# A change to a kernel

A Trainium2 kernel in raw Bass. Each change is traced through the code before it is run; then its result is given, and at the end why.

## The inputs

The reference program's inputs, by name, type and shape:

~~~text
L0_attn_x: float32 [2, 2048, 256]
L0_attn_rms_w: float32 [256]
L0_attn_Wf_w: float32 [256, 256]
L0_attn_Wf_b: float32 [256]
L0_attn_Wzg_w: float32 [256, 256]
L0_attn_Wz_w: float32 [256, 256]
L0_attn_Wga_w: float32 [256, 256]
L0_attn_Wgb_w: float32 [256, 256]
L0_attn_Wout_w: float32 [256, 256]
L0_attn_Wout_b: float32 [256]
L0_ffn_Wr: float32 [256, 4]
L0_ffn_br: float32 [4]
L0_ffn_Wg: float32 [4, 256, 1024]
L0_ffn_Wu: float32 [4, 256, 1024]
L0_ffn_Wd: float32 [4, 1024, 256]
L1_attn_W_in: float32 [1024, 256]
L1_attn_conv_w: float32 [512, 4]
L1_attn_conv_b: float32 [512]
L1_attn_W_x: float32 [160, 512]
L1_attn_W_dt: float32 [512, 128]
L1_attn_b_dt: float32 [512]
L1_attn_A_log: float32 [512, 16]
L1_attn_D: float32 [512]
L1_attn_W_out: float32 [256, 512]
L1_attn_b_out: float32 [256]
L1_ffn_weight: float32 [256, 256]
L1_ffn_bias: float32 [256]
~~~

## The kernel

This version passes the check below. Parts that the changes do not touch are left out, as marked.

~~~python
# ... lines 1 to 4 stand in the diff
P = 128
B, T, D = 2, 2048, 256
KB = D // P
TILES = B * T // P
TPC = 4
CH = TPC * P
CPB = T // CH
CHUNKS = B * CPB
TPB = T // P
S0 = 256
SB = S0 // P
NE, FF = 4, 1024
FB = FF // P
HALF = FF // 2
SLOTS = TILES + NE - 1
ROWS = SLOTS + 1
FILL = 3
WIDE = D + 2
TOKENS = B * T
XG_BUFS = 8
BW_TILE = 3
POST_BUFS = 4
DI, DS, DR, KC = 512, 16, 128, 4
# ... lines 28 to 34 stand in the diff
F32R = mybir.dt.float32r
BF16 = mybir.dt.bfloat16
I32 = mybir.dt.int32
U32 = mybir.dt.uint32
ALU = mybir.AluOpType
ACT = mybir.ActivationFunctionType
AX_X = mybir.AxisListType.X
PROJ_F, PROJ_ZG, PROJ_Z, PROJ_GA, PROJ_GB = range(5)
# ... lines 43 to 48 stand in the diff
SOFT_STEPS = 2 * DB
AHEAD = 4
POOL_SPREADS = (4, 7, 10, 11)
SPREAD_LEAD = 4
PE_X = (0, 1, 2, 3, 7, 8, 9, 10)
PE_G = (13, 14, 16, 18)
PE_DT = (21, 23, 24, 26)
PE_DL = (28, 33, 37, 41)
PE_BC = (29, 30, 31, 32)
PE_BT = 47
PE_DUT = (49, 50, 53, 54)
PE_Z = (50, 52, 53, 56, 57, 58, 60, 61)
PE_XN = (60, 62)
PE_YF = (20, 32, 35, 37)
PE_OUT = (39, 40, 43, 44, 46, 47, 48, 49)
PE_SKIP = (9, 10, 11, 12)
ACT_X = (5, 6, 12, 18)
# ... lines 66 to 96 left out
for n in (*range(DS - 3, DS), *range(DS - 3)):
    for d in range(DB):
        back = n >= DS - 3
# ... lines 100 to 119 left out
for d in range(DB):
    CLAIMED[f"X{d}"], CLAIMED[f"Z{d}"], CLAIMED[f"DL{d}"] = PE_X[KB * d], PE_Z[KB * d], PE_DL[d]
# ... lines 122 to 146 left out
def build(nc, a, out):
    with ExitStack() as ctx:
        def sem(name):
            return ctx.enter_context(nc.semaphore(name))
        def sb(stack, name, shape, dt=F32):
            return stack.enter_context(nc.sbuf_tensor(name, shape, dt))
        sorted_x = nc.dram_tensor("sorted_x", (ROWS * P, WIDE), F32).ap()
        c_rows = nc.dram_tensor("c_rows", (CHUNKS, DS, CH), F32).ap()
# ... lines 155 to 159 left out
        one = sb(ctx, "one", [P, 1])
# ... lines 161 to 167 left out
        cols1 = sb(ctx, "cols1", [P, DB, KC + 3])
        negA = sb(ctx, "negA", [P, DB, DS])
# ... lines 170 to 197 left out
        xT = sb(l0, "xT", [P, CHUNKS * KB * CH])
        f_sb = sb(l0, "f_sb", [P, SB, CH], BF16)
        z_sb = sb(l0, "z_sb", [P, SB, CH], BF16)
        og_sb = sb(l0, "og_sb", [P, SB, CH], BF16)
        h_sb = sb(l0, "h_sb", [P, SB, CH], BF16)
        gated = sb(l0, "gated", [P, SB, CH], BF16)
        carry0 = sb(l0, "carry0", [P, SB], BF16)
        sg_z = sb(l0, "sg_z", [P, SB, CH])
        sg_a = sb(l0, "sg_a", [P, SB, CH])
# ... lines 207 to 210 left out
        logitsT = rt[0:NE].rearrange("p k t e -> p (k t e)").rearrange("p (u t) -> p u t", t=CH)
# ... lines 212 to 226 left out
        hidT = [t.rearrange("p (f t) -> p f t", t=P) for t in
                (xT[:, 0:KB * CH], sg_a[:].rearrange("p s c -> p (s c)"))]
# ... lines 229 to 231 left out
        l1 = ExitStack()
        xpad = sb(l1, "xpad", [P, DB, KC - 1 + CH])
        halo = [sb(l1, f"halo{b}", [P, DB, KC - 1]) for b in range(B)]
        conv_y = sb(l1, "conv_y", [P, DB, CH])
        xc = sb(l1, "xc", [P, DB, CH])
        delta = [sb(l1, f"delta{b}", [P, DB, CH]) for b in range(B)]
        duT = [sb(l1, f"duT{b}", [P, TPC, DI]) for b in range(B)]
        bT = [sb(l1, f"bT{b}", [P, TPC, DS]) for b in range(B)]
        zy = [sb(l1, f"zy{b}", [P, TPC, DI]) for b in range(B)]
        g_out = [sb(l1, f"g_out{b}", [P, TPC, D]) for b in range(B)]
        carry1 = [sb(l1, f"carry1_{b}", [P, DS, DB]) for b in range(B)]
        xn2T = [sb(l1, f"xn2T{b}", [P, KB, CH]) for b in range(B)]
        x_ld = sb(l1, "x_ld", [P, TPC, D])
        dt_sb, bc_rows = (x_ld[:, 2 * h:2 * h + 2, :].rearrange("p t d -> p (t d)") for h in range(2))
        c_last = sb(l1, "c_last", [P, TPC])
        hst = [sb(l1, f"hst{i}", [P, DB, CH]) for i in range(STATE_BUFS)]
# ... lines 248 to 254 stand in the diff
        l1.close()
        bank = [ctx.enter_context(nc.psum_tensor(f"bank{i}", [P, 512], F32)) for i in range(8)]
        ld_x = [sem(f"ld_x{c}") for c in range(CHUNKS)]
        ld_first = sem("ld_first")
        ld_small = sem("ld_small")
        ld_w0 = sem("ld_w0")
        ld_moe = sem("ld_moe")
        gu_loaded = [sem(f"gu_loaded{i}") for i in range(2)]
        ld_w1 = sem("ld_w1")
        ld_bw = sem("ld_bw")
        zero_set = sem("zero_set")
        pool_passed = sem("pool_passed")
        sp_passed = sem("sp_passed")
        zero_filled = sem("zero_filled")
        v0 = sem("v0")
        set_done = sem("set_done")
# ... lines 271 to 321 left out
        merged = [sem(f"merged{i}") for i in range(2)]
        scan_set = sem("scan_set")
        full = [sem(f"full{i}") for i in range(8)]
        freed = [sem(f"freed{i}") for i in range(8)]
        x_padded = sem("x_padded")
        tap_ready = sem("tap_ready")
        conv_step = sem("conv_step")
        xc_ready = sem("xc_ready")
        z_ready = sem("z_ready")
        skip_added = sem("skip_added")
        soft_step = sem("soft_step")
        soft_ready = sem("soft_ready")
        du_ready = sem("du_ready")
        a_pre = sem("a_pre")
        rstd1_ready = sem("rstd1_ready")
        c_stored = sem("c_stored")
        c_loaded = [sem(f"c_loaded{i}") for i in range(2)]
# ... lines 339 to 344 stand in the diff
        scan_done = sem("scan_done")
        carry_done = sem("carry_done")
        hc_ready = sem("hc_ready")
        y_added = sem("y_added")
        y_gated = sem("y_gated")
        x1_last = sem("x1_last")
        c_turned = sem("c_turned")
        h_turned = sem("h_turned")
        h_scaled = sem("h_scaled")
        y_tile = sem("y_tile")
        y_summed = sem("y_summed")
        tile_turned = sem("tile_turned")
        tile_copied = sem("tile_copied")
        tile_out = sem("tile_out")
        tile_gated = sem("tile_gated")
        tile_done = sem("tile_done")
        stored = sem("stored")
        def place(turn, name):
            return bank[PLACE[turn, name][0]]
        def wait_full(eng, turn, name):
            number, at = PLACE[turn, name]
            eng.wait_ge(full[number], at + 1)
# ... lines 367 to 371 left out
        def is_freed(ins, turn, name):
            ins.then_inc(freed[PLACE[turn, name][0]], 1)
# ... lines 374 to 380 left out
        def _(sp):
# ... lines 382 to 396 left out
            for t, name in ((w_in, "w_in"), (w_x, "w_x"), (w_dt, "w_dt"), (w_out, "w_out"),
                            (cols1, "cols1"), (negA, "a_log")):
# ... lines 399 to 448 left out
            def store_c(c):
                wait_freed(sp, c - 1, "BC")
                sp.dma_start(c_rows[c:c + 1, :, :], bc_rows[P - DS:P, :]).then_inc(c_stored, 16)
            def load_c(q, m):
                sp.wait_ge(c_stored, 16 * q + 16)
                wait_past(sp, hc_ready, DS * q + 2 * m - 2)
                slot = 2 * m % C_BUFS
                src = c_rows[q:q + 1, 2 * m:2 * m + 2, :].broadcast_to([P, 2, CH])
# ... lines 457 to 463 left out
            for q in range(CHUNKS):
                for m in range(DS // 2):
# ... lines 466 to 486 left out
        def _(pool):
# ... lines 488 to 491 left out
            pool.memset(one[:], 1.0).then_inc(set_done, 1)
# ... lines 493 to 553 left out
            def make_du(t, d):
                pool.wait_ge(xc_ready, DB * (t + 1) + (DB if t >= 0 else d + 1))
                wait_freed(pool, t, f"DL{d}")
                pool.tensor_tensor(du[:, d, :], delta[(t + 1) % B][:, d, :], xc[:, d, :], ALU.mult).then_inc(du_ready, 1)
            def residual(q):
# ... lines 559 to 561 left out
                pool.dma_start(g_out[q % B][:], x1_xn_t[:, tiles, 0:D], accum_op=ALU.add).then_inc(res_added, 16)
            def merge(q, n):
                g, k = DS * q + n, MERGE_NO[q, n]
                pool.wait_ge(hc_ready, g + 1)
                pool.dma_start(hst[g % STATE_BUFS][:], hst[(g - 1) % STATE_BUFS][:],
                               accum_op=ALU.add).then_inc(merged[k % 2], 16)
            def spread_du(q, n):
                wait_past(pool, dbu_full, unit(q, DB * (n - DBU_BUFS) + DB))
                wait_freed(pool, q - 1, "DUT3")
                if q == 0:
                    wait_freed(pool, -1, "BT")
                at = DS * q + n
                for i in range(TPC):
                    pool.tensor_scalar(dbuT[at % DBU_BUFS][:, i, :], duT[q % B][:, i, :], bT[q % B][:, i, n:n + 1],
                                       1.0, ALU.mult, ALU.mult).then_inc(dbuT_pool, 1)
            for d in range(DB - 1):
                make_du(-1, d)
            for q in range(CHUNKS):
                for n in range(DS):
                    g = DS * q + n
                    h = hst[g % STATE_BUFS]
                    if g == CHUNKS * DS - 1:
# ... lines 584 to 593 stand in the diff
                        merge(q, n)
                    for d in range(DB):
                        if q + 1 < CHUNKS and POOL_DU[d] == n:
                            make_du(q, d)
                    if n + SPREAD_LEAD in pool_spreads(q):
                        spread_du(q, n + SPREAD_LEAD)
                    if q >= 1 and n == POOL_RES:
                        residual(q - 1)
        @block.scalar
        def _(act):
            def turn_inputs(c, u):
                for k in range(KB):
                    at = (c * KB + k) * CH
                    act.wait_ge(xr_turned, KB * c + k + 1)
                    act.copy(xT[:, at:at + CH], bank[2 * u + k][:]).then_inc(xrT_ready, 1)
            def copy_logits(c, u):
                act.wait_ge(logits_made, c + 1)
# ... lines 611 to 613 left out
            for c in range(1, CHUNKS):
                turn_inputs(c, c % 2)
                copy_logits(c - 1, (c - 1) % 2)
                if c == CHUNKS // 2 + 1:
                    act.wait_ge(ld_w0, 32)
                    act.wait_ge(ld_small, 16 * 4)
                    for k in range(KB):
                        act.activation(w0[:, :, k, :], w0[:, :, k, :], ACT.Copy,
                                       scale=cols0[:, k, 0:1]).then_inc(w0_scaled, 1)
            copy_logits(CHUNKS - 1, (CHUNKS - 1) % 2)
            def mixer(c):
                for s in range(SB):
# ... lines 626 to 628 left out
                    act.activation(f_sb[:, s, :], bank[2 + PROJ_F][:], ACT.Sigmoid,
                                   bias=cols0[:, s, 1:2]).then_inc(sig_ready, 1)
# ... lines 631 to 635 left out
            act.activation(rt[:, 2], rt[:, 1], ACT.Exp).then_inc(exp_ready, 1)
# ... lines 637 to 650 left out
            act.activation(negA[:], negA[:], ACT.Exp).then_inc(a_pre, 1)
            act.wait_ge(a_pre, 1)
            act.mul(negA[:], negA[:], -1.0).then_inc(a_pre, 1)
            def silu_out(j):
# ... lines 655 to 657 left out
                act.activation(ye[:, j % 2, :], bank[7][:, 0:D], ACT.Silu,
                               scale=xg[:, j % XG_BUFS, D:D + 1]).then_inc(ye_ready, 1)
# ... lines 660 to 677 left out
            def x_half(t, d):
                step = X_STEPS * (t + 1) + d
                b = (t + 1) % B
                wait_full(act, t, f"X{d}")
                if d == 0:
                    act.copy(xpad[:, :, 0:KC - 1], halo[b][:]).then_inc(x_padded, 1)
                act.copy(xpad[:, d, KC - 1:], place(t, f"X{d}")[:]).then_inc(x_padded, 1)
                act.wait_ge(x_padded, step + 2)
                act.activation(tap[:, d, :], xpad[:, d, 0:CH], ACT.Copy, scale=cols1[:, d, 0:1]).then_inc(tap_ready, 1)
                if d == DB - 1:
                    act.copy(halo[b][:], xpad[:, :, CH:CH + KC - 1]).then_inc(x_padded, 1)
            def silu_conv(t, d):
                wait_past(act, skip_added, t + 1)
                wait_freed(act, t, f"X{d}")
                act.activation(xc[:, d, :], conv_y[:, d, :], ACT.Silu, bias=cols1[:, d, KC:KC + 1]).then_inc(xc_ready, 1)
            def silu_gate(t, h):
                wait_full(act, t, f"G{h}")
                wait_past(act, stored, 16 * (t - 1))
                is_freed(act.activation(g_out[t % B][:, 2 * h:2 * h + 2, :], place(t, f"G{h}")[:], ACT.Silu), t, f"G{h}")
            def silu_z(t):
                wait_freed(act, t - 1, "Z3")
                act.activation(zy[t % B][:], zy[t % B][:], ACT.Silu).then_inc(z_ready, 1)
            def turn_y(t, d):
                wait_full(act, t, f"YF{d}")
# ... lines 702 to 723 stand in the diff
                                  place(t, f"DUT{d}")[:].rearrange("p (t d) -> p t d", d=P)), t, f"DUT{d}")
            def slot(q, u):
                if q + 1 < CHUNKS:
                    if u in ACT_X:
                        x_half(q, ACT_X.index(u))
                    if u in ACT_SOFT:
                        softplus(q, ACT_SOFT.index(u))
                    if u in ACT_DUT:
                        turn_du(q, ACT_DUT.index(u))
                if u == ACT_SILU:
                    for h in range(2):
                        silu_gate(q, h)
                    if q + 1 < CHUNKS:
                        for d in range(DB):
                            silu_conv(q, d)
                    silu_z(q)
                    act.preload_act_table_set("natural_log_exp_and_others")
# ... lines 741 to 743 left out
            def spread_du(q, p):
                n, i = divmod(p, TPC)
                if n in pool_spreads(q):
                    return
                if p == 0:
                    wait_freed(act, q - 1, "DUT3")
                    if q == 0:
                        wait_freed(act, -1, "BT")
                if i == 0:
                    wait_past(act, dbu_full, unit(q, DB * (n - DBU_BUFS) + DB))
                act.activation(dbuT[(DS * q + n) % DBU_BUFS][:, i, :], duT[q % B][:, i, :], ACT.Copy,
                               scale=bT[q % B][:, i, n:n + 1]).then_inc(dbuT_act, 1)
            def decay(q, u):
                n, d = divmod(u, DB)
                if q == 0 and n == 0:
                    wait_freed(act, -1, f"DL{d}")
                elif u == 0:
                    wait_freed(act, q - 1, "DL3")
                at = unit(q, u)
# ... lines 763 to 786 stand in the diff
            turn_du(-1, 2)
            decay(0, 1)
            turn_du(-1, 3)
            for p in range(TPC - FIRST_PIECES):
                spread_du(0, p)
            for q in range(CHUNKS):
                for u in range(UNITS):
                    if q > 0 or u > 1:
                        decay(q, u)
                    if u + AHEAD < UNITS:
                        if q > 0 or u + AHEAD >= TPC:
                            spread_du(q, u + AHEAD)
                    elif q + 1 < CHUNKS:
                        spread_du(q + 1, u + AHEAD - UNITS)
                    slot(q, u)
            act.wait_ge(c_turned, 1)
            for i in range(TPC):
                act.wait_ge(h_turned, i + 1)
                act.activation(zy[(CHUNKS - 2) % B][:, i, :], bank[LAST_TURNED[i]][:], ACT.Copy,
                               scale=c_last[:, i:i + 1]).then_inc(h_scaled, 1)
# ... lines 807 to 811 left out
        def _(v):
# ... lines 813 to 821 left out
            def statistics(i):
# ... lines 823 to 828 left out
                then(v.tensor_tensor(mean, me, mo, ALU.add))
# ... lines 830 to 832 left out
                then(v.tensor_tensor(sq, qe, qo, ALU.add))
                then(v.scalar_tensor_tensor(var, sq, 1.0 / D, diff, ALU.mult, ALU.add))
                v.tensor_scalar(tmp0[:, 0, part], var, EPS, None, ALU.add)
                v.tensor_scalar(tmp0[:, 1, part], var, 1.0 + EPS, EPS * EPS, ALU.mult, ALU.add).then_inc(stats_ready, 1)
# ... lines 837 to 864 left out
            for k in range(PARTS - 1):
                part = bias_b[0:PARTS, :, 0, :]
                then(v.tensor_copy(part, biases))
                then(v.scalar_tensor_tensor(biases, part, taken[:, k:k + 1], biases, ALU.mult, ALU.add))
# ... lines 869 to 887 left out
            then(v.tensor_tensor(logits, logits, per_expert(br), ALU.add))
# ... lines 889 to 895 left out
            then(v.tensor_reduce(rs[:, 2, :], ex, AX_X, ALU.add))
# ... lines 897 to 901 left out
            for e in range(NE):
                then(v.tensor_tensor_scan(cum[:, :, e], rs[:, 3, :], tot[:, :, e], 0.0, ALU.mult, ALU.add))
            def place_rows():
# ... lines 905 to 909 left out
                then(v.tensor_reduce(nt, cmp, AX_X, ALU.add))
                then(v.tensor_tensor_scan(end, rs[:, 3, 0:NE], nt, 0.0, ALU.mult, ALU.add))
                then(v.tensor_tensor(start, end, nt, ALU.subtract))
                then(v.tensor_tensor(cum, cum, tot, ALU.subtract))
                then(v.tensor_tensor(cum, cum, rank_ps, ALU.add))
                then(v.scalar_tensor_tensor(cum, per_expert(start), float(P), cum, ALU.mult, ALU.add))
                then(v.tensor_tensor(cum, cum, oh, ALU.mult))
                then(v.tensor_reduce(rs[:, 7, :], cum, AX_X, ALU.add))
# ... lines 918 to 923 left out
                then(v.tensor_reduce(eidf[:, :, NE - 1], ef, AX_X, ALU.add))
                v.tensor_copy(eid[:], eidf[:, :, NE - 1]).then_inc(eid_ready, 1)
            def mixer(c, b):
# ... lines 927 to 944 left out
                for s in range(SB):
# ... lines 946 to 955 left out
                    w2 = chain(v.tensor_tensor_scan(h_sb[:, s, :], f_sb[:, s, :], z_sb[:, s, :],
                                                    carry0[:, s:s + 1], ALU.mult, ALU.add))
                    v.wait_ge(v_l0, w2)
                    chain(v.tensor_copy(carry0[:, s:s + 1], h_sb[:, s, CH - 1:CH]))
# ... lines 960 to 971 left out
                for h in range(2):
# ... lines 973 to 975 left out
                    v.tensor_tensor(mix_st[:, 2 * h:2 * h + 2, :],
                                    bank[7 - h][:].rearrange("p (t d) -> p t d", d=D),
                                    xn_st[:, 2 * h:2 * h + 2, 0:D], ALU.add).then_inc(mix_added, 1)
# ... lines 979 to 995 left out
            def residual(j):
# ... lines 997 to 1004 left out
                v.tensor_tensor(x1_e, x1_e, xm_in[:, u, 0:D], ALU.add).then_inc(x1_made, 1)
# ... lines 1006 to 1010 left out
                v.tensor_scalar(mv_e[:, u, 2:3], mv_e[:, u, 1:2], EPS, None, ALU.add).then_inc(var_ready, 1)
# ... lines 1012 to 1016 left out
            def binary_weights():
                v.wait_ge(ld_bw, 16)
                then(v.tensor_reduce(bw_a[:], bw_w, AX_X, ALU.add, apply_absolute_value=True))
                then(v.tensor_scalar(bw_a[:], bw_a[:], 1.0 / D, None, ALU.mult))
                then(v.tensor_scalar(bw_t[:], bw_w, 0.0, None, ALU.is_ge))
                then(v.tensor_scalar(bw_t[:], bw_t[:], 2.0, -1.0, ALU.mult, ALU.add))
# ... lines 1023 to 1025 left out
                v.tensor_tensor(bw_t[:], bw_t[:], bw_w, ALU.add).then_inc(bw_ready, 1)
            hidden(0, 0)
            hidden(0, 1)
            binary_weights()
            for j in range(1, SLOTS):
                hidden(j, 0)
                hidden(j, 1)
                residual(j - 1)
                if j >= 2:
                    normed_row(j - 2)
            normed_row(SLOTS - 2)
            residual(SLOTS - 1)
            normed_row(SLOTS - 1)
            v.wait_ge(bw_ready, 1)
            v.sem_inc(layer0_done, 1)
            v.wait_ge(layer0_done, 5)
            for b in range(B):
                v.memset(carry1[b][:], 0.0).then_inc(scan_set, 1)
# ... lines 1044 to 1050 stand in the diff
            def conv(t, d, part):
                M, step = place(t, f"X{d}"), 2 * DB * (t + 1) + 2 * d
                if part == 0:
                    v.wait_ge(tap_ready, DB * (t + 1) + d + 1)
                    v.scalar_tensor_tensor(M[:], M[:], cols1[:, d, KC - 1:KC], tap[:, d, :], ALU.mult,
                                           ALU.add).then_inc(conv_step, 1)
                if part == 1:
                    v.wait_ge(conv_step, step + 1)
                    v.scalar_tensor_tensor(M[:], xpad[:, d, 1:1 + CH], cols1[:, d, 1:2], M[:], ALU.mult,
                                           ALU.add).then_inc(conv_step, 1)
                if part == 2:
                    v.wait_ge(conv_step, step + 2)
                    is_freed(v.scalar_tensor_tensor(conv_y[:, d, :], xpad[:, d, 2:2 + CH], cols1[:, d, 2:3], M[:],
                                                    ALU.mult, ALU.add), t, f"X{d}")
            def gate_y(q, i):
                v.wait_ge(y_added, ADDED[q, DS - 1, DB - 1])
                v.wait_ge(z_ready, q + 1)
# ... lines 1068 to 1075 stand in the diff
            def z_part(t, i):
                wait_full(v, t, f"Z{i}")
                is_freed(v.tensor_copy(zy[(t + 1) % B][:, i, :], place(t, f"Z{i}")[:]), t, f"Z{i}")
            def dt_rows(t):
                wait_full(v, t, "DT")
                is_freed(v.tensor_copy(dt_sb, place(t, "DT")[:]), t, "DT")
            def bc(t):
                wait_full(v, t, "BC")
                wait_past(v, c_stored, 16 * (t + 1))
                is_freed(v.tensor_copy(bc_rows, place(t, "BC")[:]), t, "BC")
            def turn_b(t):
                wait_full(v, t, "BT")
                rows = place(t, "BT")[:].rearrange("p (t n) -> p t n", n=P)
                if t == CHUNKS - 2:
                    v.tensor_copy(c_last[:], rows[:, :, P - 1]).then_inc(c_turned, 1)
                is_freed(v.tensor_copy(bT[(t + 1) % B][:], rows[:, :, P - 2 * DS:P - DS]), t, "BT")
            def result(t, h):
                g = g_out[(t - 1) % B][:, 2 * h:2 * h + 2, :]
                wait_full(v, t, f"OUT{h}")
# ... lines 1095 to 1100 stand in the diff
                        conv(q, *divmod(DVE_CONV.index(u), KC - 1))
                    if u == DVE_DT:
                        dt_rows(q)
                    if u in DVE_DELTA:
                        make_delta(q, DVE_DELTA.index(u))
                    if u == DVE_BC:
                        bc(q)
                    if u == DVE_BT:
                        turn_b(q)
                    if u in DVE_Z:
                        z_part(q, DVE_Z.index(u))
                if q >= 1:
                    if u in DVE_GATE:
                        gate_y(q - 1, DVE_GATE.index(u))
                    results = DVE_RESULT if q + 1 < CHUNKS else LAST_RESULT
                    if u in results:
# ... lines 1117 to 1128 stand in the diff
            z_part(-1, 0)
            z_part(-1, 1)
# ... lines 1131 to 1141 stand in the diff
            turn_b(-1)
            z_part(-1, 3)
            wait_freed(v, -1, "DUT3")
            wait_freed(v, -1, "BT")
            for i in range(TPC - FIRST_PIECES, TPC):
                first_piece(i)
            for q in range(CHUNKS):
# ... lines 1149 to 1154 stand in the diff
                    v.wait_ge(dA_ready, at + 1)
                    held = divmod(DS * q + n - STATE_BUFS, DS)
                    if held[0] >= 0 and held[1] in merges(held[0]).values():
                        k = MERGE_NO[held[0], held[1] + 1]
                        v.wait_ge(merged[k % 2], 16 * (k // 2 + 1))
                    elif held[0] >= 0:
                        v.wait_ge(y_added, ADDED[(*held, d)])
                    v.tensor_tensor_scan(h[:, d, :], dA[:, at % DA_BUFS, :], bank[4 + u % 2][:],
                                         carry1[q % B][:, n, d:d + 1], ALU.mult, ALU.add).then_inc(scan_done, 1)
                    slot(q, u)
            def sum_tile(i):
                z, h = zy[(CHUNKS - 1) % B][:, i, :], bank[LAST_TURNED[i]]
                v.wait_ge(h_scaled, i + 1)
                v.wait_ge(y_tile, i + 1)
                v.tensor_tensor(h[:], bank[i][:], zy[(CHUNKS - 2) % B][:, i, :], ALU.add).then_inc(y_summed, 1)
                v.wait_ge(y_summed, i + 1)
                v.tensor_tensor(z, h[:], z, ALU.mult).then_inc(y_gated, 1)
            def tile_result(i):
# ... lines 1173 to 1176 left out
                v.tensor_tensor(g, g, x_ld[:, i, :], ALU.add).then_inc(tile_done, 1)
            v.wait_ge(z_ready, CHUNKS)
            v.wait_ge(hc_ready, CHUNKS * DS - 1)
# ... lines 1180 to 1186 left out
        def _(pe):
# ... lines 1188 to 1200 left out
            def logits(c, u):
                pe.wait_ge(xrT_ready, KB * c + KB)
                wait_past(pe, logits_copied, c - 1)
                for k in range(KB):
                    at = (c * KB + k) * CH
                    ins = pe.matmul(bank[4 + u][0:NE, :], w_r[:, k, :], xT[:, at:at + CH], start=(k == 0),
# ... lines 1207 to 1234 left out
            def project(c, s, w):
# ... lines 1236 to 1245 left out
                for k in range(KB):
                    ins = pe.matmul(bank[2 + w][:], w0[:, w, k, s * P:(s + 1) * P],
                                    xT[:, bass.ds((c * KB + k) * CH, CH)], start=(k == 0), stop=(k == KB - 1))
# ... lines 1249 to 1336 left out
            for i in range(IDLE_PRODUCTS):
                pe.matmul(bank[0][:], w_in[:, 0, 0:P], w_in[:, 0, 0:CH], start=True, stop=True)
# ... lines 1339 to 1343 left out
            def turn_xn2(t, k):
                pe.wait_ge(xn2_in, 16 * (t + 2))
                M = claim(t, f"XN{k}")
                for i in range(TPC):
                    ins = pe.transpose(M[:, i * P:(i + 1) * P], x_ld[:, i, k * P:(k + 1) * P], ident[:])
                is_full(ins, t, f"XN{k}")
            def x_half(t, d, k):
                if d == 0 and k == 0:
                    wait_freed(pe, t - 1, "XN1")
                M = claim(t, f"X{d}") if k == 0 else place(t, f"X{d}")
                ins = pe.matmul(M[:], w_in[:, k, d * P:(d + 1) * P], xn2T[(t + 1) % B][:, k, :], start=(k == 0),
# ... lines 1355 to 1357 left out
            def z_part(t, i, k):
                M = claim(t, f"Z{i}") if k == 0 else place(t, f"Z{i}")
                ins = pe.matmul(M[:], xn2T[(t + 1) % B][:, k, i * P:(i + 1) * P], w_in[:, k, DI:2 * DI], start=(k == 0),
# ... lines 1361 to 1363 left out
            def gate_half(t, h, i):
                M = claim(t, f"G{h}") if i == 0 else place(t, f"G{h}")
                o, r = M[:, i * D:(i + 1) * D], (2 * h + i) * P
                if i == 0:
                    pe.matmul(M[:], ones_b[:], bias_b[:, B_GATE].rearrange("p h d -> p (h d)"), start=True, stop=False)
# ... lines 1369 to 1373 left out
            def turn_y(t, d):
                if d == 0:
                    pe.wait_ge(y_gated, TPC * t)
                M = claim(t, f"YF{d}")
                for i in range(TPC):
                    ins = pe.transpose(M[:, i * P:(i + 1) * P], zy[(t - 1) % B][:, i, d * P:(d + 1) * P], ident[:])
                is_full(ins, t, f"YF{d}")
            def low_rank(t, name, lo, n, d):
# ... lines 1382 to 1385 left out
                M = claim(t, name) if d == 0 else place(t, name)
                ins = pe.matmul(M[0:n, :], w_x[:, d, lo:lo + n], xc[:, d, :], start=(d == 0), stop=(d == DB - 1))
                if d == DB - 1:
                    is_full(ins, t, name)
            def dt(t, d):
                if d == 0:
                    wait_freed(pe, t, "DT")
                M = claim(t, f"DL{d}")
                is_full(pe.matmul(M[:], w_dt[:, d * P:(d + 1) * P], dt_sb, start=True, stop=True), t, f"DL{d}")
            def turn_b(t):
                wait_freed(pe, t, "BC")
                M = claim(t, "BT")
                for i in range(TPC):
                    ins = pe.transpose(M[:, i * P:(i + 1) * P], bc_rows[:, i * P:(i + 1) * P], ident[:])
                is_full(ins, t, "BT")
            def turn_du(t, d):
# ... lines 1402 to 1405 left out
                M = claim(t, f"DUT{d}")
                for i in range(TPC):
                    ins = pe.transpose(M[:, i * P:(i + 1) * P], du[:, d, i * P:(i + 1) * P], ident[:])
                is_full(ins, t, f"DUT{d}")
            def out_proj(t, h, part):
                i, half = divmod(part, 2)
                if h == 0 and part == 0:
                    wait_freed(pe, t, "YF3")
                M = claim(t, f"OUT{h}") if part == 0 else place(t, f"OUT{h}")
                o, r = M[:, i * D:(i + 1) * D], (2 * h + i) * P
                if part == 0:
                    pe.matmul(M[:], ones_b[:], bias_b[:, B_OUT].rearrange("p h d -> p (h d)"), start=True, stop=False)
# ... lines 1418 to 1422 left out
            def slot(q, u):
                if q + 1 < CHUNKS and u in PE_X:
                    x_half(q, *divmod(PE_X.index(u), KB))
                if u in PE_G:
                    gate_half(q, *divmod(PE_G.index(u), 2))
# ... lines 1428 to 1437 left out
                if q >= 1 and u in outs:
                    out_proj(q, *divmod(outs.index(u), TPC))
# ... lines 1440 to 1443 left out
                if q + 1 < CHUNKS and u in PE_Z:
                    z_part(q, *divmod(PE_Z.index(u), KB))
                if q + 2 < CHUNKS and u in PE_XN:
                    turn_xn2(q, PE_XN.index(u))
            def spread(q, u):
                n, d = divmod(u, DB)
# ... lines 1450 to 1452 left out
                elif d == 0:
                    made = sum(k not in on_pool for k in range(n + 1))
                    pe.wait_ge(dbuT_act, TPC * (DS - len(POOL_SPREADS)) * q + TPC * made - FIRST_PIECES)
                    if q == 0 and n == 0:
                        pe.wait_ge(dbuT_first, FIRST_PIECES)
                wait_past(pe, scan_done, unit(q, u - 1))
                for i in range(TPC):
                    ins = pe.transpose(bank[4 + u % 2][:, i * P:(i + 1) * P],
                                       dbuT[(DS * q + n) % DBU_BUFS][:, i, d * P:(d + 1) * P], ident[:])
                ins.then_inc(dbu_full, 1)
            def add_skip(q, i):
                wait_past(pe, y_gated, TPC * (q - 1) + i + 1 if q else 0)
                for d in range(DB):
                    ins = pe.matmul(bank[i][:, d * P:(d + 1) * P], xc[:, d, i * P:(i + 1) * P], diag_d[:, d, :],
                                    start=(d == 0), stop=False)
                if i == TPC - 1:
                    ins.then_inc(skip_added, 1)
            def add_up(q, n, d):
                if n in merges(q):
                    k = MERGE_NO[q, n]
                    pe.wait_ge(merged[k % 2], 16 * (k // 2 + 1))
                pe.wait_ge(hc_ready, DS * q + n + 1)
                for i in range(TPC):
                    ins = pe.matmul(bank[i][:, d * P:(d + 1) * P],
# ... lines 1477 to 1483 stand in the diff
                    M = claim(-2, f"XN{k}") if half == 0 else place(-2, f"XN{k}")
                    for i in range(half * TPC // 2, (half + 1) * TPC // 2):
                        ins = pe.transpose(M[:, i * P:(i + 1) * P], x_ld[:, i, k * P:(k + 1) * P], ident[:])
                    if half == 1:
                        is_full(ins, -2, f"XN{k}")
            for d in range(DB):
                for k in range(KB):
                    x_half(-1, d, k)
            for i in range(2):
                for k in range(KB):
                    z_part(-1, i, k)
            for d in range(2):
                low_rank(-1, "DT", 0, DR, d)
            for k in range(KB):
                turn_xn2(-1, k)
            for d in range(2, DB):
                low_rank(-1, "DT", 0, DR, d)
# ... lines 1501 to 1530 left out
            def turn_last(i, d):
                last = hst[(DS * CHUNKS - 1) % STATE_BUFS]
                return pe.transpose(bank[LAST_TURNED[i]][:, d * P:(d + 1) * P], last[:, d, i * P:(i + 1) * P], ident[:])
            def add_tile(n, i):
                pe.wait_ge(hc_ready, DS * (CHUNKS - 1) + n + 1)
                for d in range(DB):
                    ins = pe.matmul(bank[i][:, d * P:(d + 1) * P],
                                    hst[(DS * (CHUNKS - 1) + n) % STATE_BUFS][:, d, i * P:(i + 1) * P],
# ... lines 1539 to 1542 left out
            last_scan = unit(CHUNKS - 1, DB * (DS - 1))
            for d in range(DB - 1):
                pe.wait_ge(scan_done, last_scan + d + 1)
# ... lines 1546 to 1549 left out
            add_tile(DS - 2, 0)
            pe.wait_ge(scan_done, last_scan + DB)
# ... lines 1552 to 1556 left out
            for i in range(1, TPC):
                add_tile(DS - 2, i)
# ... lines 1559 to 1578 left out
def kernel(L0_attn_x, L0_attn_rms_w, L0_attn_Wf_w, L0_attn_Wf_b, L0_attn_Wzg_w, L0_attn_Wz_w, L0_attn_Wga_w,
# ... lines 1580 to 1582 left out
    import numpy as np
    import concourse.bacc as bacc
    from concourse.bass_utils import run_bass_kernel_spmd
# ... lines 1586 to 1595 left out
    arrays = {
# ... lines 1597 to 1612 left out
        "cols1": np.concatenate([rows(L1_attn_conv_w)] + [rows(c)[:, :, None] for c in
# ... lines 1614 to 1628 left out
~~~

## The check

Each version is built for the chip and then run in the instruction-level simulator with its race detector on. The run must end, and the outputs must be finite and agree with the reference within bounds. A version can fail by a data race, a semaphore race, a deadlock, NaN or inf, wrong values, a read of memory that it has not written, or a refusal by the build. The simulator fills memory that was never written with NaN and refuses most reads of bytes that still belong to an earlier tile.

## Change 1, to the kernel above

~~~diff
--- before.py
+++ after.py
@@ -1,4 +1,3 @@
-import math
 from contextlib import ExitStack
 import concourse.bass as bass
 from concourse import mybir
@@ -28,7 +27,6 @@
 DB = DI // P
 XR = DR + 2 * DS
 EPS = 1e-5
-CAP = 16.0
 PARTS = 3
 B_MIX, B_GATE, B_OUT = range(3)
 F32 = mybir.dt.float32
@@ -43,6 +41,7 @@
 UNITS = DS * DB
 STATE_BUFS = 5
 C_BUFS = 4
+CARRY_AT = 1
 DBU_BUFS = 3
 DA_BUFS = 8
 X_STEPS = DB + 2
@@ -248,7 +247,6 @@
         c_bc = sb(l1, "c_bc", [P, C_BUFS, CH])
         dbuT = [sb(l1, f"dbuT{i}", [P, TPC, DI]) for i in range(DBU_BUFS)]
         dA = sb(l1, "dA", [P, DA_BUFS, CH])
-        cap_dt = sb(l1, "cap_dt", [P, DB])
         diag_d = sb(l1, "diag_d", [P, DB, P])
         soft = du = xpad[:, :, KC - 1:]
         tap = y_fin = conv_y
@@ -339,6 +337,7 @@
         dA_ready = sem("dA_ready")
         dbuT_act = sem("dbuT_act")
         dbuT_first = sem("dbuT_first")
+        relu_ready = sem("relu_ready")
         du_last = sem("du_last")
         dbuT_pool = sem("dbuT_pool")
         dbu_full = sem("dbu_full")
@@ -584,10 +583,8 @@
                         break
                     pool.wait_ge(scan_done, unit(q, DB * n + DB))
                     if q < CHUNKS - B:
-                        pool.tensor_copy(carry1[q % B][:, n, :], h[:, :, CH - 1]).then_inc(carry_done, 1)
+                        pool.wait_ge(carry_done, g + 1)
                     pool.wait_ge(c_loaded[n // 2 % 2], 64 * q + 16 * (n // 4 + 1))
-                    if q < CHUNKS - B:
-                        pool.wait_ge(carry_done, g + 1)
                     c = c_bc[:, n % C_BUFS, :].unsqueeze(1).broadcast_to([P, DB, CH])
                     pool.tensor_tensor(h[:], h[:], c, ALU.mult).then_inc(hc_ready, 1)
                     if n in merges(q):
@@ -702,22 +699,15 @@
                 if d == 0 and t + 1 < CHUNKS:
                     act.wait_ge(xc_ready, DB * (t + 1) + DB)
                 is_freed(act.copy(y_fin[:, d, :], place(t, f"YF{d}")[:]), t, f"YF{d}")
-            def below_cap(t, d):
+            def softplus(t, d):
+                M, step = place(t, f"DL{d}"), SOFT_STEPS * (t + 1) + 2 * d
                 wait_full(act, t, f"DL{d}")
-                act.activation(soft[:, d, :], place(t, f"DL{d}")[:], ACT.Relu, bias=cap_dt[:, d:d + 1],
-                               scale=-1.0).then_inc(soft_step, 1)
-            def exp_capped(d, step):
-                act.wait_ge(soft_step, step)
+                act.activation(soft[:, d, :], M[:], ACT.Abs, bias=cols1[:, d, KC + 1:KC + 2]).then_inc(soft_step, 1)
+                act.activation(M[:], M[:], ACT.Relu, bias=cols1[:, d, KC + 1:KC + 2])
+                act.wait_ge(soft_step, step + 1)
                 act.activation(soft[:, d, :], soft[:, d, :], ACT.Exp, scale=-1.0).then_inc(soft_step, 1)
-            def ln_capped(d, step):
-                act.wait_ge(soft_step, step)
-                act.activation(soft[:, d, :], soft[:, d, :], ACT.Ln, bias=one[:],
-                               scale=math.exp(CAP)).then_inc(soft_ready, 1)
-            def softplus(t, d):
-                step = SOFT_STEPS * (t + 1) + 2 * d
-                below_cap(t, d)
-                exp_capped(d, step + 1)
-                ln_capped(d, step + 2)
+                act.wait_ge(soft_step, step + 2)
+                act.activation(soft[:, d, :], soft[:, d, :], ACT.Ln, bias=one[:]).then_inc(soft_ready, 1)
             def turn_du(t, d):
                 wait_full(act, t, f"DUT{d}")
                 is_freed(act.copy(duT[(t + 1) % B][:, :, d * P:(d + 1) * P],
@@ -763,24 +753,34 @@
                 wait_past(act, scan_done, at - DA_BUFS + 1)
                 act.activation(dA[:, at % DA_BUFS, :], delta[q % B][:, d, :], ACT.Exp,
                                scale=negA[:, d, n:n + 1]).then_inc(dA_ready, 1)
-            act.wait_ge(scan_set, 4)
+            act.wait_ge(scan_set, 3)
             for d in range(DB):
                 x_half(-1, d)
             for d in range(DB):
                 silu_conv(-1, d)
             act.preload_act_table_set("natural_log_exp_and_others")
-            below_cap(-1, 0)
-            below_cap(-1, 1)
-            exp_capped(0, 1)
-            below_cap(-1, 2)
-            exp_capped(1, 2)
-            ln_capped(0, 3)
-            below_cap(-1, 3)
-            exp_capped(2, 4)
-            ln_capped(1, 5)
-            exp_capped(3, 6)
-            ln_capped(2, 7)
-            ln_capped(3, 8)
+            def first_abs(d):
+                wait_full(act, -1, f"DL{d}")
+                act.activation(soft[:, d, :], place(-1, f"DL{d}")[:], ACT.Abs,
+                               bias=cols1[:, d, KC + 1:KC + 2]).then_inc(soft_step, 1)
+            def first_exp(d, step):
+                act.wait_ge(soft_step, step)
+                act.activation(soft[:, d, :], soft[:, d, :], ACT.Exp, scale=-1.0).then_inc(soft_step, 1)
+            def first_ln(d, step):
+                act.wait_ge(soft_step, step)
+                act.activation(soft[:, d, :], soft[:, d, :], ACT.Ln, bias=one[:]).then_inc(soft_ready, 1)
+            first_abs(0)
+            first_abs(1)
+            first_exp(0, 1)
+            first_abs(2)
+            first_exp(1, 2)
+            first_ln(0, 3)
+            first_abs(3)
+            first_exp(2, 4)
+            first_ln(1, 5)
+            first_exp(3, 6)
+            first_ln(2, 7)
+            first_ln(3, 8)
             turn_du(-1, 0)
             decay(0, 0)
             turn_du(-1, 1)
@@ -1044,7 +1044,6 @@
             for b in range(B):
                 ins = v.memset(halo[b][:], 0.0)
             ins.then_inc(scan_set, 1)
-            v.tensor_scalar(cap_dt[:], cols1[:, :, KC + 1], -1.0, CAP, ALU.mult, ALU.add).then_inc(scan_set, 1)
             for d in range(DB):
                 v.tensor_scalar(diag_d[:, d, :], ident[:], cols1[:, d, KC + 2:KC + 3], None,
                                 ALU.mult).then_inc(scan_set, 1)
@@ -1068,8 +1067,8 @@
                 v.tensor_tensor(zy[q % B][:, i, :], bank[i][:], zy[q % B][:, i, :], ALU.mult).then_inc(y_gated, 1)
             def make_delta(t, d):
                 v.wait_ge(soft_ready, DB * (t + 1) + d + 1)
-                is_freed(v.scalar_tensor_tensor(delta[(t + 1) % B][:, d, :], place(t, f"DL{d}")[:],
-                                                cols1[:, d, KC + 1:KC + 2], soft[:, d, :], ALU.add, ALU.max), t, f"DL{d}")
+                is_freed(v.tensor_tensor(delta[(t + 1) % B][:, d, :], place(t, f"DL{d}")[:], soft[:, d, :], ALU.add),
+                         t, f"DL{d}")
             def turn_xn2(t, k):
                 wait_full(v, t, f"XN{k}")
                 is_freed(v.tensor_copy(xn2T[t % B][:, k, :], place(t, f"XN{k}")[:]), t, f"XN{k}")
@@ -1095,6 +1094,10 @@
                 wait_freed(v, t - 1, "G1")
                 is_freed(v.tensor_tensor(g, place(t, f"OUT{h}")[:].rearrange("p (t d) -> p t d", d=D), g, ALU.mult),
                          t, f"OUT{h}")
+            def keep_carry(g):
+                q, n = divmod(g, DS)
+                v.wait_ge(scan_done, DB * g + DB)
+                v.tensor_copy(carry1[q % B][:, n, :], hst[g % STATE_BUFS][:, :, CH - 1]).then_inc(carry_done, 1)
             def slot(q, u):
                 if q + 1 < CHUNKS:
                     if u in DVE_CONV:
@@ -1117,12 +1120,19 @@
                         result(q, results.index(u))
                 if q + 2 < CHUNKS and u in DVE_XN:
                     turn_xn2(q, DVE_XN.index(u))
-            v.wait_ge(scan_set, 8)
+            v.wait_ge(scan_set, 7)
             for k in range(KB):
                 turn_xn2(-2, k)
             for d in range(DB):
                 for part in range(KC - 1):
                     conv(-1, d, part)
+            def first_relu(d, step):
+                M = place(-1, f"DL{d}")
+                v.wait_ge(soft_step, step)
+                v.tensor_scalar(M[:], M[:], cols1[:, d, KC + 1:KC + 2], 0.0, ALU.add, ALU.max).then_inc(relu_ready, 1)
+            def first_delta(d):
+                v.wait_ge(relu_ready, d + 1)
+                make_delta(-1, d)
             def first_piece(i):
                 v.tensor_scalar(dbuT[0][:, i, :], duT[0][:, i, :], bT[0][:, i, 0:1], None,
                                 ALU.mult).then_inc(dbuT_first, 1)
@@ -1131,11 +1141,15 @@
             dt_rows(-1)
             for k in range(KB):
                 turn_xn2(-1, k)
-            make_delta(-1, 0)
-            make_delta(-1, 1)
+            first_relu(0, 1)
+            first_relu(1, 2)
+            first_relu(2, 4)
+            first_delta(0)
+            first_relu(3, 6)
+            first_delta(1)
             bc(-1)
-            make_delta(-1, 2)
-            make_delta(-1, 3)
+            first_delta(2)
+            first_delta(3)
             wait_freed(v, -1, "DL3")
             v.tensor_tensor(du[:, DB - 1, :], delta[0][:, DB - 1, :], xc[:, DB - 1, :], ALU.mult).then_inc(du_last, 1)
             z_part(-1, 2)
@@ -1149,6 +1163,8 @@
                 if q > 1:
                     v.wait_ge(carry_done, DS * (q - 1))
                 for u in range(UNITS):
+                    if u % DB == CARRY_AT and (q or u > DB) and DS * q + u // DB <= DS * (CHUNKS - B):
+                        keep_carry(DS * q + u // DB - 1)
                     n, d = divmod(u, DB)
                     h, at = hst[(DS * q + n) % STATE_BUFS], unit(q, u)
                     v.wait_ge(dbu_full, at + 1)
@@ -1477,7 +1493,7 @@
                                     hst[(DS * q + n) % STATE_BUFS][:, d, i * P:(i + 1) * P], ident[:],
                                     is_transpose=True, start=False, stop=(n == DS - 1 and d == DB - 1))
                 ins.then_inc(y_added, 1)
-            pe.wait_ge(scan_set, 8)
+            pe.wait_ge(scan_set, 7)
             for half in range(2):
                 pe.wait_ge(xn2_first[half], 16)
                 for k in range(KB):
~~~

### Trace

1. The diff in order.
   - `import math`, `CAP`, `cap_dt` go. `CARRY_AT = 1` and semaphore `relu_ready` come.
   - Pool loses its `tensor_copy` into `carry1`. Its wait on `carry_done` moves before the `c_loaded` wait.
   - ACT `softplus` becomes Abs into `soft`, Relu in place in the DL bank, Exp, Ln. The first chunk uses `first_abs`, `first_exp`, `first_ln`.
   - `scan_set` thresholds drop: ACT 4 to 3, Vector and PE 8 to 7.
   - `make_delta` becomes a two-tensor add of the DL bank and `soft`.
   - `keep_carry(g)` on Vector writes `carry1` and increments `carry_done`.
   - `first_relu` and `first_delta` on Vector serve chunk -1.

2. `scan_set` counts. The increments left are two `carry1` memsets (1, 2), the last halo memset (3), and four `diag_d` writes (4 to 7). ACT needs the halos and waits for 3. The old fourth increment came from `cap_dt`, which ACT no longer reads. PE and Vector wait for 7, the full sum. One engine makes all of them in queue order, so 3 means halo. The counts agree.

3. Is `cols1` loaded for ACT? The loads' waits are left out. The `scan_set` increments still come after `v.wait_ge(layer0_done, 5)`, and the lower threshold takes away only the `cap_dt` write from what ACT is ordered behind.

4. `soft_step` for chunk -1. ACT order: abs0 makes 1, abs1 2, exp0 (waits 1) 3, abs2 4, exp1 (waits 2) 5, ln0 (waits 3), abs3 6, exp2 (waits 4) 7, ln1 (waits 5), exp3 (waits 6) 8, ln2 (waits 7), ln3 (waits 8). Each wait names the producer of the data it reads. Total 8 equals `SOFT_STEPS`, so chunk 0 starts at step 8.

5. `first_relu` waits: (0,1), (1,2), (2,4), (3,6) are the numbers of abs0, abs1, abs2, abs3. Abs is ACT's only access to that bank while it holds DL in chunk -1, so Vector rewrites the bank only after ACT has finished reading it. `first_delta(d)` waits `relu_ready >= d + 1`, and relus are issued in order 0, 1, 2, 3. `make_delta` then waits `soft_ready >= d + 1`. Both operands are complete.

6. Could the first chunk's new Vector order deadlock? `first_relu(2, 4)` precedes `first_delta(0)`, so DL2 must become full without DL0 freed. In the old ACT order `below_cap(-1, 2)` already came before `ln_capped(0, 3)`, and DL0 was freed only after that Ln, so DL2 was already independent of DL0's release. DL3 might reuse DL0's bank. `first_relu(3, 6)` comes after `first_delta(0)`, so that works. `bc(-1)` keeps its place after delta 1, which already required cap3 and hence DL3. No new circle appears.

7. Steady `softplus(t, d)`: step = 8(t+1)+2d. For t=0, d=0: Abs makes 9, Exp waits 9 and makes 10, Ln waits 10. For t=6, d=3: step 62, Abs 63, Exp 64. Right at both ends.

8. The Relu carries no increment. Can Vector's add read an unfinished bank? Relu is queued before Exp and Ln. The Trainium skill gives ScalarE a strict FIFO queue and engine-attached increments that fire on completion. Ln must also sit through Exp's completion, and Exp is behind Relu, so `soft_ready` comes after Relu. The code uses the same form elsewhere: only the last halo memset signals.

9. Abs reads M and the next ACT instruction writes M without a wait. Both stream on one FIFO engine, element by element in the same order, so on the chip the later write at an element likely follows the earlier read. Relu reads M as PE left it, which `wait_full` covers. Relu reads nothing Abs writes.

10. Values: relu(x+b) + ln(1 + exp(-|x+b|)) is softplus. `bias` is applied before the function, and Exp has scale -1. In `first_relu`, add then max 0 gives the same Relu. Abs and Relu are filler functions that the Trainium skill puts in every table set, so the preloaded set holds them. ACT and Vector write fp32 to PSUM, which is legal, and `make_delta` has one PSUM input.

11. `soft` shares bytes with `xpad` and `du`. Abs writes at the same place as the old Relu, behind the same `wait_full`. `make_du` waits for DL to be freed, after the add has read `soft`. `first_relu` touches only the bank.

12. `keep_carry` trips, with CHUNKS = 8, DS = 16, UNITS = 64. For q=0, u=1 is skipped by `u > DB`; u=5 keeps g=0; u=61 keeps g=14. For q=1, u=1 keeps g=15. The limit `DS * q + u // DB <= 96` last holds at q=6, u=1, which keeps g=95. So g runs 0 to 95 once each, exactly q < 6, and `carry_done` ends at 96.

13. Does it wait for the scan it copies? g=0 waits `scan_done` 4, and units 0 to 4 have been issued. g=95 waits 384, and unit 384 was issued just before. The waits name earlier instructions of the same queue, so they end.

14. Readers of the carry. Scan of q reads `carry1[q % B]` from q-2. At q=2 Vector waits 16, and g=15 was issued at q=1, u=1. At q=7 it waits 96, issued at q=6, u=1. Overwrite of `carry1[q%B][:, n]` follows the scans of that n through `scan_done`. Memset bytes serve q=0 and 1.

15. Pool multiplies `hst` in place. It now waits `carry_done >= g + 1`; only Vector increments, in g order, so the copy of g is complete before `h` is scaled. Merges into `hst[g]` come after `hc_ready`, later still.

16. Does the delay close a cycle? `hc_ready` of g now needs Vector to reach unit 4(g+1)+1, hence to have scanned unit 4(g+1). That scan waits for state g-4 to be added, or merged through g-3, both earlier on Pool. It also needs PE to spread that unit. If PE added state n before spreading the next state's first unit, PE would hang. PE's main loop is left out. The printed `back = n >= DS - 3` shows the last three states handled in the next chunk, a lag of about three states.

17. Another path: PE's `turn_du` at `PE_DUT` 49 to 54 needs Pool's `make_du`. An iteration n now needs unit 4n+4, one unit more. `POOL_DU` is left out; the DL times 28 to 41 leave room. The gate of chunk q-1 needs state 15 scaled, now possible once Vector passes q, u=1; `PE_SKIP` at 9 to 12 puts the gates well later.

18. The printed counts all close. The riskiest access is Pool's in-place scaling against Vector's carry copy, closed by `pool.wait_ge(carry_done, g + 1)`; the unsignalled Relu comes next, closed by Ln behind it on ACT. What remains is a hang through the left-out PE order, which looks unlikely. The forecast is a pass.

Verdict before the run: it passes the check (chance of passing: 83 in 100).

### Result

The version passed the check. It also gave the right result on a Trainium2 chip.

## Why change 1 passed

A near version failed with a data race:

~~~text
RaceCondition: Single-core race (core 0)
WRITE(hst0) without proper synchronization with prior op READ(hst0) which is Pool instruction #163, but this WRITE is only synchronized with Pool instructions through #162.
Prior Instruction I-1433 :  PL TensorCopy wait:S[scan_done]>=4 out=[dt.float32@carry1_0_set:[[64, 128], [1, 4]]] in=[dt.float32@hst0_set+511:[[2048, 128], [512, 4]]]  update:S[carry_done]++1
Current Instruction I-1435 :  PL TensorTensor wait:S[c_loaded0]>=16 out=[dt.float32@hst0_set:[[2048, 128], [1, 2048]]] in=[dt.float32@hst0_set:[[2048, 128], [1, 2048]], dt.float32@c_bc_set:[[2048, 128], [0, 4], [1, 512]]] op=AluOpType.mult  update:S[hc_ready]++1
~~~

From that version to this one (the hunks that bear on the fault; 13 others are left out):

~~~diff
--- before.py
+++ after.py
@@ -44,4 +42,5 @@
 STATE_BUFS = 5
 C_BUFS = 4
+CARRY_AT = 1
 DBU_BUFS = 3
 DA_BUFS = 8
@@ -585,5 +584,5 @@
                     pool.wait_ge(scan_done, unit(q, DB * n + DB))
                     if q < CHUNKS - B:
-                        pool.tensor_copy(carry1[q % B][:, n, :], h[:, :, CH - 1]).then_inc(carry_done, 1)
+                        pool.wait_ge(carry_done, g + 1)
                     pool.wait_ge(c_loaded[n // 2 % 2], 64 * q + 16 * (n // 4 + 1))
                     c = c_bc[:, n % C_BUFS, :].unsqueeze(1).broadcast_to([P, DB, CH])
@@ -1094,4 +1095,8 @@
                 is_freed(v.tensor_tensor(g, place(t, f"OUT{h}")[:].rearrange("p (t d) -> p t d", d=D), g, ALU.mult),
                          t, f"OUT{h}")
+            def keep_carry(g):
+                q, n = divmod(g, DS)
+                v.wait_ge(scan_done, DB * g + DB)
+                v.tensor_copy(carry1[q % B][:, n, :], hst[g % STATE_BUFS][:, :, CH - 1]).then_inc(carry_done, 1)
             def slot(q, u):
                 if q + 1 < CHUNKS:
@@ -1148,4 +1164,6 @@
                     v.wait_ge(carry_done, DS * (q - 1))
                 for u in range(UNITS):
+                    if u % DB == CARRY_AT and (q or u > DB) and DS * q + u // DB <= DS * (CHUNKS - B):
+                        keep_carry(DS * q + u // DB - 1)
                     n, d = divmod(u, DB)
                     h, at = hst[(DS * q + n) % STATE_BUFS], unit(q, u)
~~~

The easiest place to break was the end of each state. Pool multiplies `hst` in place with `pool.tensor_tensor(h[:], h[:], c, ALU.mult)`, while the last column of that state must first be copied into `carry1`.

In the near version Pool made that copy itself, and no wait on `carry_done` stood between the copy and the multiply. The message names exactly that pair. I-1433 reads `hst0`; I-1435 writes `hst0`, synchronized with Pool only through #162, while the copy is #163. The deciding rule is the message's: issue order on Pool alone does not order a read before a later write. The Trainium skill likewise says that consecutive Pool instructions are no barrier between Q7 cores. Both operands here start at the same partition, so harm on the chip from the near version is unproved (not run).

This version moves the copy to Vector as `keep_carry`, whose increment follows the copy. `pool.wait_ge(carry_done, g + 1)` now stands before the multiply. Only Vector increments `carry_done`, once for each g from 0 to 95 in order, so the count g + 1 means that copy g is complete. The version before the change was protected by the same wait after its own copy. `v.wait_ge(scan_done, DB * g + DB)` orders the copy behind the four scans that write the state.

The trace in hindsight. Steps 12, 13 and 15 decided it; step 15 names the wait that the near version lacked, and their counts recompute: g from 0 to 95, `carry_done` ending at 96, the last wait at 384. Step 16 is false in "both earlier on Pool": a plain held state waits on `y_added`, which PE's `add_up` increments; only the merge is issued by Pool. Step 16's three-state lag, step 17's `POOL_DU` and gate timing, and step 6's bank reuse rested on left-out lines or a guess. Step 17's use of `PE_SKIP` does not hold: `add_skip` waits on `y_gated`, so the skips come after the gates and do not show that the gates come later than u=1. The pass settles the hang doubts for this build, and shows that the checker accepted the unsignalled Relu and the Abs-then-Relu pair of steps 8 and 9. The chip run gave the right result.

To carry over. When a copy out of a buffer is followed by an in-place Pool rewrite of that buffer, check that Pool waits for the copy's completion, even where Pool issued the copy itself.
